# Fp8 overflow guard moved one FFN pass earlier, and the tensor engine's FFN pass loop unrolled

A Trainium2 kernel in raw Bass, reviewed for correctness before it was run.

## The reference

~~~python
import numpy as np
import jax
import jax.numpy as jnp
def _softmax(x, axis=-1):
    return jax.nn.softmax(x, axis=axis)
def _gelu(x):
    return jax.nn.gelu(x, approximate=True)
def _silu(x):
    return jax.nn.silu(x)
def _sigmoid(x):
    return jax.nn.sigmoid(x)
def _layernorm(x, axis=-1, eps=1e-05):
    m = jnp.mean(x, axis=axis, keepdims=True)
    v = jnp.var(x, axis=axis, keepdims=True)
    return (x - m) / jnp.sqrt(v + eps)
def _scatter_add(tgt, idx, src, axis=0):
    return tgt.at[idx].add(src)
def _segment_sum(src, seg, n):
    return jax.ops.segment_sum(src, seg, n)
kernel_name = 'mk_hybrid_d1_jaxref_r8_7be352'
def setup_inputs(seed: int=0):
    np.random.seed(seed)
    _w = jnp.asarray
    def _L0_attn_a_setup():
        import jax, jax.numpy as jnp
        import numpy as np
        HIDDEN = 256
        KEY = 256
        EPS = 1e-05
        key = jax.random.key(seed)
        k1, k2, k3 = jax.random.split(key, 3)
        B, S = (4, 256)
        x = jax.random.normal(k1, (B, S, HIDDEN), dtype=jnp.float32)
        bq = 1.0 / np.sqrt(HIDDEN)
        qkv = jax.random.uniform(k2, (HIDDEN, KEY * 3), minval=-bq, maxval=bq, dtype=jnp.float32)
        bo = 1.0 / np.sqrt(KEY)
        o_proj = jax.random.uniform(k3, (KEY, HIDDEN), minval=-bo, maxval=bo, dtype=jnp.float32)
        gamma = jnp.ones((HIDDEN,), dtype=jnp.float32)
        beta = jnp.zeros((HIDDEN,), dtype=jnp.float32)
        return {'x': x, 'qkv': qkv, 'o_proj': o_proj, 'gamma': gamma, 'beta': beta}
    _L0_attn_a_in = _L0_attn_a_setup()
    def _L0_attn_b_setup():
        import jax, jax.numpy as jnp
        import numpy as np
        T, B, H, N2 = (512, 2, 256, 8)
        def _s4d_kernel(log_dt, A_real_log, A_imag, C_re, C_im, L):
            dt = jnp.exp(log_dt)[:, None]
            A = -jnp.exp(A_real_log) + 1j * A_imag
            dtA = A * dt
            C = (C_re + 1j * C_im) * (jnp.exp(dtA) - 1.0) / A
            vander = jnp.exp(dtA[:, :, None] * jnp.arange(L))
            return 2.0 * jnp.einsum('hn,hnl->hl', C, vander).real
        key = jax.random.key(seed)
        k1, k2, k3, k4, k5 = jax.random.split(key, 5)
        x = jax.random.normal(k1, (T, B, H), dtype=jnp.float32)
        D_param = jax.random.normal(k2, (H,), dtype=jnp.float32)
        u = jax.random.uniform(k3, (H,), dtype=jnp.float32)
        log_dt = u * (jnp.log(0.1) - jnp.log(0.001)) + jnp.log(0.001)
        A_real_log = jnp.full((H, N2), jnp.log(0.5), dtype=jnp.float32)
        A_imag = jnp.broadcast_to(np.pi * jnp.arange(N2, dtype=jnp.float32), (H, N2))
        C_re = jax.random.normal(k4, (H, N2), dtype=jnp.float32)
        C_im = jax.random.normal(k5, (H, N2), dtype=jnp.float32)
        return {'x': x, 'D_param': D_param, 'log_dt': log_dt, 'A_real_log': A_real_log, 'A_imag': A_imag, 'C_re': C_re, 'C_im': C_im}
    _L0_attn_b_in = _L0_attn_b_setup()
    def _L0_ffn_setup():
        import jax, jax.numpy as jnp
        import numpy as np
        B, S, H, I = (1, 64, 256, 768)
        def _quantized_matmul(x, w, scale):
            wq = w.astype(jnp.float8_e4m3fn).astype(x.dtype)
            y = jnp.einsum('bsi,io->bso', x, wq)
            return y * scale
        key = jax.random.key(seed)
        ks = jax.random.split(key, 7)
        return {'x': jax.random.normal(ks[0], (B, S, H), dtype=jnp.float32), 'gate_w': jax.random.normal(ks[1], (H, I), dtype=jnp.float32) * 0.02, 'up_w': jax.random.normal(ks[2], (H, I), dtype=jnp.float32) * 0.02, 'down_w': jax.random.normal(ks[3], (I, H), dtype=jnp.float32) * 0.02, 'gate_scale': jax.random.uniform(ks[4], (I,), dtype=jnp.float32, minval=0.5, maxval=1.5), 'up_scale': jax.random.uniform(ks[5], (I,), dtype=jnp.float32, minval=0.5, maxval=1.5), 'down_scale': jax.random.uniform(ks[6], (H,), dtype=jnp.float32, minval=0.5, maxval=1.5)}
    _L0_ffn_in = _L0_ffn_setup()
    _d = {'L0_attn_a_x': _L0_attn_a_in['x'], 'L0_attn_a_qkv': _L0_attn_a_in['qkv'], 'L0_attn_a_o_proj': _L0_attn_a_in['o_proj'], 'L0_attn_a_gamma': _L0_attn_a_in['gamma'], 'L0_attn_a_beta': _L0_attn_a_in['beta'], 'L0_attn_b_D_param': _L0_attn_b_in['D_param'], 'L0_attn_b_log_dt': _L0_attn_b_in['log_dt'], 'L0_attn_b_A_real_log': _L0_attn_b_in['A_real_log'], 'L0_attn_b_A_imag': _L0_attn_b_in['A_imag'], 'L0_attn_b_C_re': _L0_attn_b_in['C_re'], 'L0_attn_b_C_im': _L0_attn_b_in['C_im'], 'L0_ffn_gate_w': _L0_ffn_in['gate_w'], 'L0_ffn_up_w': _L0_ffn_in['up_w'], 'L0_ffn_down_w': _L0_ffn_in['down_w'], 'L0_ffn_gate_scale': _L0_ffn_in['gate_scale'], 'L0_ffn_up_scale': _L0_ffn_in['up_scale'], 'L0_ffn_down_scale': _L0_ffn_in['down_scale']}
    _x0 = _d['L0_attn_a_x']
    _d['L0_attn_a_x'] = jax.random.normal(jax.random.fold_in(jax.random.key(seed), 1), (2, 512, 256), dtype=_x0.dtype)
    del _x0
    return _d
def reference(L0_attn_a_x, L0_attn_a_qkv, L0_attn_a_o_proj, L0_attn_a_gamma, L0_attn_a_beta, L0_attn_b_D_param, L0_attn_b_log_dt, L0_attn_b_A_real_log, L0_attn_b_A_imag, L0_attn_b_C_re, L0_attn_b_C_im, L0_ffn_gate_w, L0_ffn_up_w, L0_ffn_down_w, L0_ffn_gate_scale, L0_ffn_up_scale, L0_ffn_down_scale):
    def _L0_attn_a_ref(x, qkv, o_proj, gamma, beta):
        import jax, jax.numpy as jnp
        import numpy as np
        HIDDEN = 256
        KEY = 256
        EPS = 1e-05
        residual = x
        mu = jnp.mean(x, axis=-1, keepdims=True)
        var = jnp.mean((x - mu) ** 2, axis=-1, keepdims=True)
        x_norm = (x - mu) / jnp.sqrt(var + EPS) * gamma + beta
        q = x_norm @ qkv[:, :KEY]
        k = x_norm @ qkv[:, KEY:2 * KEY]
        v = x_norm @ qkv[:, 2 * KEY:]
        scale = 1.0 / jnp.sqrt(jnp.float32(KEY))
        scores = jnp.einsum('bsk,btk->bst', q, k) * scale
        S_len = x.shape[1]
        causal = jnp.tril(jnp.ones((S_len, S_len), dtype=bool))
        scores = jnp.where(causal[None], scores, -jnp.inf)
        attn = jax.nn.softmax(scores, axis=-1)
        out = attn @ v
        out = out @ o_proj
        return out + residual
    def _L0_attn_b_ref(x, D_param, log_dt, A_real_log, A_imag, C_re, C_im):
        import jax, jax.numpy as jnp
        import numpy as np
        T, B, H, N2 = (512, 2, 256, 8)
        def _s4d_kernel(log_dt, A_real_log, A_imag, C_re, C_im, L):
            dt = jnp.exp(log_dt)[:, None]
            A = -jnp.exp(A_real_log) + 1j * A_imag
            dtA = A * dt
            C = (C_re + 1j * C_im) * (jnp.exp(dtA) - 1.0) / A
            vander = jnp.exp(dtA[:, :, None] * jnp.arange(L))
            return 2.0 * jnp.einsum('hn,hnl->hl', C, vander).real
        seq_len = x.shape[0]
        residual = x * D_param
        xb = jnp.transpose(x, (1, 2, 0))
        k = _s4d_kernel(log_dt, A_real_log, A_imag, C_re, C_im, seq_len)
        n = 2 * seq_len
        k_f = jnp.fft.rfft(k, n=n)
        x_f = jnp.fft.rfft(xb, n=n)
        out = jnp.fft.irfft(x_f * k_f, n=n)[..., :seq_len]
        return jnp.transpose(out, (2, 0, 1)) + residual
    def _L0_ffn_ref(x, gate_w, up_w, down_w, gate_scale, up_scale, down_scale):
        import jax, jax.numpy as jnp
        import numpy as np
        B, S, H, I = (1, 64, 256, 768)
        def _quantized_matmul(x, w, scale):
            wq = w.astype(jnp.float8_e4m3fn).astype(x.dtype)
            y = jnp.einsum('bsi,io->bso', x, wq)
            return y * scale
        gate = jax.nn.silu(_quantized_matmul(x, gate_w, gate_scale))
        up = _quantized_matmul(x, up_w, up_scale)
        fuse = gate * up
        return _quantized_matmul(fuse, down_w, down_scale)
    x = L0_attn_a_x
    x = x + _L0_attn_a_ref(_layernorm(x, axis=-1), L0_attn_a_qkv, L0_attn_a_o_proj, L0_attn_a_gamma, L0_attn_a_beta)
    x = x + _L0_ffn_ref(_layernorm(x, axis=-1), L0_ffn_gate_w, L0_ffn_up_w, L0_ffn_down_w, L0_ffn_gate_scale, L0_ffn_up_scale, L0_ffn_down_scale)
    x = x + _L0_attn_b_ref(_layernorm(x, axis=-1), L0_attn_b_D_param, L0_attn_b_log_dt, L0_attn_b_A_real_log, L0_attn_b_A_imag, L0_attn_b_C_re, L0_attn_b_C_im)
    x = x + _L0_ffn_ref(_layernorm(x, axis=-1), L0_ffn_gate_w, L0_ffn_up_w, L0_ffn_down_w, L0_ffn_gate_scale, L0_ffn_up_scale, L0_ffn_down_scale)
    return x
_drawn_inputs = setup_inputs
def setup_inputs(seed=0):
    import zlib
    import numpy as np
    out = dict(_drawn_inputs(seed))
    spreads = {'L0_attn_a_gamma': (1.0, 0.6),
     'L0_attn_a_beta': (0.0, 0.529),
     'L0_attn_b_A_real_log': (-0.6931471824645996, 0.6)}
    factors = {'L0_ffn_gate_scale': 6.029,
     'L0_ffn_up_scale': 6.994,
     'L0_ffn_down_scale': 6.831,
     'L0_attn_b_log_dt': 29.568,
     'L0_attn_b_A_imag': 46.624,
     'L0_attn_b_C_re': 26.36,
     'L0_attn_b_C_im': 44.736}
    for name, (base, spread) in spreads.items():
        noise = np.random.default_rng([zlib.crc32(name.encode()), seed]).standard_normal(out[name].shape)
        drawn = base * np.exp(spread * noise) if base else spread * noise
        out[name] = jnp.asarray(drawn.astype(out[name].dtype))
    for name, factor in factors.items():
        out[name] = (out[name] * factor).astype(out[name].dtype)
    return out
~~~

## The kernel before

This version passed the check below.

Parts that the change does not touch are left out, as marked.

~~~python
from contextlib import ExitStack
import numpy as np
import concourse.bass as bass
from concourse import mybir
F32 = mybir.dt.float32
F16 = mybir.dt.float16
BF16 = mybir.dt.bfloat16
U32 = mybir.dt.uint32
I32 = mybir.dt.int32
ALU = mybir.AluOpType
ACT = mybir.ActivationFunctionType
AX_X = mybir.AxisListType.X
P = 128
EPS = 1e-5
MASKED = -3.0e38
WARM_UP = 14
ROUND = 1.5 * 2.0**23
FP8_LARGEST = 464.0
LOG2E = float(np.float32(np.log2(np.e)))
LN2_HI = 0.693145751953125
LN2_LO = float(np.log(2.0) - LN2_HI)
TWO_PI = [6.28125, 0.0019340515136718750, float(2 * np.pi - 6.28125 - 0.0019340515136718750)]
PI_BELOW = float(np.nextafter(np.float32(np.pi), np.float32(0)))
def hybrid_layer(nc, x, qkv, o_proj, gamma, beta, d_param, log_dt, a_real_log, a_imag, c_re, c_im,
                 gate_w, up_w, down_w, gate_scale, up_scale, down_scale, out):
    B, S, H = x.shape
    KEY = qkv.shape[1] // 3
    I = gate_w.shape[1]
    N = a_imag.shape[1]
    T = S // P
    C = H // P
    M = I // P
    K = B * T
    HN = C * N
    assert KEY == H and C == 2 and T == 4 and B == 2 and H * 2 == 512
    ctx = ExitStack()
    with ctx:
        def sb(name, shape, dt=F32):
            return ctx.enter_context(nc.sbuf_tensor(name, shape, dt))
        def sem(name):
            return ctx.enter_context(nc.semaphore(name))
# ... lines 42 to 72 left out
        largest = sb("largest", [P, 4])
        beyond = sb("beyond", [P, 4])
        down_scale_all = sb("down_scale_all", [P, H])
        ident = sb("ident", [P, P])
# ... lines 77 to 101 left out
        FUSED = 4
        fused = sb("fused", [P, FUSED, S])
        f_head = sb("f_head", [P, M, S], F16)
        f_tail = sb("f_tail", [P, M, S], F16)
        s4d_in = sb("s4d_in", [P, 4, HN])
        e_in = sb("e_in", [P, HN + C])
        s4d = sb("s4d", [P, 40, HN + C])
        two_k = sb("two_k", [P, HN + C], I32)
        taps = sb("taps", [P, 2, C])
        taps_all = sb("taps_all", [P, 2, H])
        x_lag = sb("x_lag", [P, T, H])
        x2_lag = sb("x2_lag", [P, T, H])
        psum = ctx.enter_context(nc.psum_tensor("psum", [P, 8, 512], F32))
        taps_dram = nc.dram_tensor("taps_dram", (2, H), F32)
        x_loaded = [sem(f"x_loaded{n}") for n in range(K // 2)]
        q_loaded, k_loaded, v_loaded, wo_loaded = sem("q_loaded"), sem("k_loaded"), sem("v_loaded"), sem("wo_loaded")
        params_loaded, scales_loaded = sem("params_loaded"), sem("scales_loaded")
        a_loaded, c_loaded = sem("a_loaded"), sem("c_loaded")
        w_loaded = [sem("gate_loaded"), sem("up_loaded"), sem("down_loaded")]
        down_scale_loaded = sem("down_scale_loaded")
        taps_stored, taps_loaded, out_stored = sem("taps_stored"), sem("taps_loaded"), sem("out_stored")
        pool_step = sem("pool_step")
        ident_ready, consts_ready = sem("ident_ready"), sem("consts_ready")
        params_turned, params_ready = sem("params_turned"), sem("params_ready")
        scales_turned, scales_ready = sem("scales_turned"), sem("scales_ready")
        dve_step = sem("dve_step")
        stats_ready = [sem(f"stats_ready{n}") for n in range(4)]
        rstd_ready = [sem(f"rstd_ready{n}") for n in range(4)]
        shift_ready = [None] + [sem(f"shift_ready{n}") for n in (1, 2, 3)]
        z2_ready = sem("z2_ready")
        z_ready, z_turned = sem("z_ready"), sem("z_turned")
        xn_by_act, xn_by_dve = sem("xn_by_act"), sem("xn_by_dve")
        w_turned_pe, w_turned_ready = sem("w_turned_pe"), sem("w_turned_ready")
        wqk_made, wvo_made, wqk_ready, wvo_ready = sem("wqk_made"), sem("wvo_made"), sem("wqk_ready"), sem("wvo_ready")
        g_made, g_by_act, g_by_dve = sem("g_made"), sem("g_by_act"), sem("g_by_dve")
        v_made, v_by_act, v_by_dve = sem("v_made"), sem("v_by_act"), sem("v_by_dve")
        x_plus_ready = sem("x_plus_ready")
        scores_made, max_ready, probs_ready = sem("scores_made"), sem("max_ready"), sem("probs_ready")
        probs_turned, probs_cols_ready = sem("probs_turned"), sem("probs_cols_ready")
        attn_made, x1_ready = sem("attn_made"), sem("x1_ready")
        squares_ready, norms_made, norms_read = sem("squares_ready"), sem("norms_made"), sem("norms_read")
        x_plus_scales_ready = sem("x_plus_scales_ready")
        beyond_ready, beyond_summed = sem("beyond_ready"), sem("beyond_summed")
        fit_ready, bound_squared, bound_ready = sem("fit_ready"), sem("bound_squared"), sem("bound_ready")
        grid_ready, gate_up_ready, down_ready = sem("grid_ready"), sem("gate_up_ready"), sem("down_ready")
        h_ready = [sem("h_first_ready"), sem("h_second_ready")]
        h_turned, h_head_ready, h_tail_ready = sem("h_turned"), sem("h_head_ready"), sem("h_tail_ready")
        gate_made, up_made, gated_ready = sem("gate_made"), sem("up_made"), sem("gated_ready")
        fused_ready, f_head_ready = sem("fused_ready"), sem("f_head_ready")
        f_tail_by_pool, f_tail_by_dve = sem("f_tail_by_pool"), sem("f_tail_by_dve")
        down_made, down_read = sem("down_made"), sem("down_read")
        x2_by_pool, x2_by_dve, x3_ready, lag_ready, x4_by_pool, x4_by_dve = sem("x2_by_pool"), sem("x2_by_dve"), sem("x3_ready"), sem("lag_ready"), sem("x4_by_pool"), sem("x4_by_dve")
        tanh_in, tanh_out, trig_in, trig_out, magnitude_ready, taps_ready = sem("tanh_in"), sem("tanh_out"), sem("trig_in"), sem("trig_out"), sem("magnitude_ready"), sem("taps_ready")
        POOL_TAILS = (1, 3, 4)
        DVE_TAILS = tuple(m for m in range(M) if m not in POOL_TAILS)
        BANK_WT, BANK_WQK, BANK_WVO, BANK_PARAMS, BANK_SCALES, BANK_NORMS = [4, 5, 3], 2, 3, 7, 4, 5
        BANK_Z = [[0, 1], [4, 5]]
        BANK_G = [[6, 7], [0, 1]]
        BANK_V = [[2, 3], [4, 5]]
        BANK_S, BANK_PT, BANK_O = [6, 7], [2, 3], [0, 1]
        raws = (gate_raw, up_raw, down_raw)
        def flat(tensor):
            return tensor[:].rearrange("p c n -> p (c n)")
        BANK_H, BANK_GATE, BANK_UP, BANK_DOWN = [4, 5], [6, 2], [7, 3], [0, 1]
        x_tiles = x.rearrange("b (t p) h -> p (b t) h", p=P)
        out_tiles = out.rearrange("b (t p) h -> p (b t) h", p=P)
        tile_of = [(b, t) for b in range(B) for t in range(T)]
        block = ctx.enter_context(nc.Block())
        @block.sync
        def _(sp):
            def load_x(n):
                sp.dma_start(x_in[:, 2 * n:2 * n + 2, :], x_tiles[:, 2 * n:2 * n + 2, :]).then_inc(x_loaded[n], 16)
            def load_chunks(to, array, loaded):
                sp.dma_start(to, array.rearrange("(c p) n -> p c n", p=P)).then_inc(loaded, 16)
            def load_rows(to, vectors, loaded):
                at = 0
                for vector in vectors:
                    n = vector.shape[0] // P
                    sp.dma_start(to[at:at + n, :], vector.rearrange("(m p) -> m p", p=P)).then_inc(loaded, 16)
                    at += n
            load_x(0)
            load_chunks(qkv_sb[:, :, 0:KEY], qkv[:, 0:KEY], q_loaded)
            load_x(1)
            load_chunks(qkv_sb[:, :, KEY:2 * KEY], qkv[:, KEY:2 * KEY], k_loaded)
            load_rows(param_rows, (gamma, beta, log_dt, d_param), params_loaded)
# ... lines 187 to 195 left out
            sp.wait_ge(taps_ready, 1)
            with nc.allow_non_contiguous_dma(reason="256 taps, one per partition"):
                for k in range(2):
                    sp.dma_start(taps_dram.ap()[k].rearrange("(c p) -> p c", p=P), taps[:, k, :]).then_inc(taps_stored, 16)
# ... lines 200 to 212 left out
        def _(pool):
# ... lines 214 to 226 left out
            load_s4d(1, a_imag, a_loaded)
            def inverse_std(n, k, count=1, twice=False, negative_mean=False):
                pool.wait_ge(stats_ready[n], k + count)
                factor, eps = (1.0 + EPS, EPS * EPS) if twice else (1.0, EPS)
# ... lines 231 to 301 left out
            for k in range(0, K, 2):
                inverse_std(0, k, 2, twice=True)
                if k == T - 2:
                    load_s4d(2, c_re, c_loaded)
# ... lines 306 to 334 left out
            for part in pieces:
                mark(pool.tensor_tensor(flat(down_q)[:, part], flat(down_raw)[:, part], grid[2][:, part], ALU.subtract))
            inverse_std(1, 0, 2, negative_mean=True)
            pool.wait_ge(bound_squared, 1)
            pool.tensor_tensor(bound[:, 4, :], bound[:, 3, :], pos_half[:], ALU.pow).then_inc(bound_ready, 1)
            taps_begin()
            inverse_std(1, 2, 2, negative_mean=True)
            pool.wait_ge(fit_ready, 1)
            for m in range(M):
                pool.tensor_scalar(down16[:, m, :], down_q[:, m, :], bound[:, 6, m:m + 1], 1.0, ALU.mult,
                                   ALU.mult).then_inc(down_ready, 1)
            inverse_std(1, T, 2, negative_mean=True)
            taps_middle()
            inverse_std(1, T + 2, 2, negative_mean=True)
            taps_end()
            def tail(n, m):
# ... lines 351 to 364 left out
            for n in range(2 * B):
                first = T * (n - 1)
                if n in (1, 2):
# ... lines 368 to 376 left out
                    if n == 2:
                        add_lag(2)
                        add_lag(3)
                        tail(n, POOL_TAILS[0])
                    inverse_std(3, first, 2, negative_mean=True)
                    tail(n, POOL_TAILS[1])
                    inverse_std(3, first + 2, 2)
# ... lines 384 to 394 left out
        def _(act):
            def turned(w):
                act.wait_ge(w_turned_pe, w + 1)
                act.activation(w_turned[:, w, :, :].rearrange("p c n -> p (c n)"), psum[:, BANK_WT[w], :],
                               ACT.Copy).then_inc(w_turned_ready, 1)
            def xn_chunk(b):
                act.wait_ge(params_ready, 1)
                act.wait_ge(z_turned, C * b + 1)
                act.activation(xn_cols[:, b, 0, :], psum[:, BANK_Z[b][0], :], ACT.Identity, scale=gammas[:, 0:1],
                               bias=betas[:, 0:1]).then_inc(xn_by_act, 1)
            def g_part(b):
                act.wait_ge(g_made, C * b + 1)
                act.activation(g_cols[:, b, 0, :], psum[:, BANK_G[b][0], :], ACT.Copy,
                               scale=float(KEY) ** -0.5).then_inc(g_by_act, 1)
            def v_part(b):
                act.wait_ge(v_made, 2 * b + 1)
                act.activation(v_rows[:, b, 0:2, :].rearrange("p t n -> p (t n)"), psum[:, BANK_V[b][0], :],
                               ACT.Copy).then_inc(v_by_act, 1)
            turned(0)
            turned(1)
            xn_chunk(0)
            act.wait_ge(wqk_made, 1)
            act.activation(wqk[:].rearrange("p c n -> p (c n)"), psum[:, BANK_WQK, :], ACT.Copy).then_inc(wqk_ready, 1)
            act.wait_ge(tanh_in, 1)
            act.activation(s4d[:, 3, :], s4d[:, 2, :], ACT.Tanh, scale=0.5).then_inc(tanh_out, 1)
            turned(2)
            g_part(0)
            act.wait_ge(wvo_made, 1)
            act.activation(wvo[:].rearrange("p c n -> p (c n)"), psum[:, BANK_WVO, :], ACT.Copy).then_inc(wvo_ready, 1)
            xn_chunk(1)
            act.wait_ge(trig_in, 1)
# ... lines 426 to 429 left out
            act.wait_ge(scales_turned, 1)
            act.activation(scales[:], psum[:, BANK_SCALES, 0:2 * M], ACT.Copy).then_inc(scales_ready, 1)
            def square_weights(w):
                act.wait_ge(w_loaded[w], 16)
# ... lines 434 to 443 left out
            def exp_scores(k):
                W = P * (k % T + 1)
                act.wait_ge(max_ready, k + 1)
                if k >= 2:
                    act.wait_ge(probs_turned, k - 1)
                act.activation(probs[:, k % 2, 0:W], psum[:, BANK_S[k % 2], 0:W], ACT.Exp,
                               bias=neg_max[:, k:k + 1], accum_out=row_sum[:, k:k + 1]).then_inc(probs_ready, 1)
            def copy_probs(k):
                W = P * (k % T + 1)
                act.wait_ge(probs_turned, k + 1)
                if k >= 2:
                    act.wait_ge(attn_made, k - 1)
                act.activation(probs_cols[:, k % 2, 0:W], psum[:, BANK_PT[k % 2], 0:W],
                               ACT.Copy).then_inc(probs_cols_ready, 1)
            def copy_h(n):
                for c in range(C):
                    act.wait_ge(h_turned, C * n + c + 1)
                    act.activation(h_head[:, c, :], psum[:, BANK_H[c], :], ACT.Copy).then_inc(h_head_ready, 1)
            square_weights(0)
            exp_scores(0)
# ... lines 464 to 481 left out
            def gate(n, m):
                act.wait_ge(gate_made, M * n + m + 1)
                act.activation(gated[:, m % 2, :], psum[:, BANK_GATE[m % 2], :], ACT.Silu,
                               scale=gate_scales[:, m:m + 1]).then_inc(gated_ready, 1)
            for n in range(2 * B):
# ... lines 487 to 489 left out
                for m in range(M):
# ... lines 491 to 493 left out
                    act.activation(f_head[:, m, :], fused[:, m % FUSED, :], ACT.Copy).then_inc(f_head_ready, 1)
                    if n == 0 and m in (1, 2):
                        for k in range(T + 2 * (m - 1), T + 2 * m):
                            normalise(1, k, x1)
                    if n == 1 and m == 2:
                        for t in range(T):
                            act.wait_ge(shift_ready[2], t + 1)
                            act.activation(x_lag[:, t, :], x2[:, t, :], ACT.Identity, scale=rstd[:, 2, t:t + 1],
                                           bias=neg_mean_rstd[:, 2, t:t + 1]).then_inc(z2_ready, 1)
                    if n in (1, 2) and m == 3:
                        for k in range(T * (n - 1), T * (n - 1) + 2):
                            normalise(3, k, x3)
        @block.vector
        def _(dve):
# ... lines 508 to 534 left out
            dve.wait_ge(params_turned, 1)
            dve.tensor_copy(params[:], psum[:, BANK_PARAMS, 0:4 * C]).then_inc(params_ready, 1)
            def xn_chunk(b):
                dve.wait_ge(params_ready, 1)
                dve.wait_ge(z_turned, C * b + 2)
                dve.tensor_scalar(xn_cols[:, b, 1, :], psum[:, BANK_Z[b][1], :], gammas[:, 1:2], betas[:, 1:2],
                                  ALU.mult, ALU.add).then_inc(xn_by_dve, 1)
            def g_chunk(b):
                dve.wait_ge(g_made, C * b + 2)
                dve.tensor_scalar(g_cols[:, b, 1, :], psum[:, BANK_G[b][1], :], float(KEY) ** -0.5, None,
                                  ALU.mult).then_inc(g_by_dve, 1)
            def v_half(b):
                dve.wait_ge(v_made, 2 * b + 2)
                dve.tensor_copy(v_rows[:, b, 2:4, :].rearrange("p t n -> p (t n)"),
                                psum[:, BANK_V[b][1], :]).then_inc(v_by_dve, 1)
            W2 = HN + C
            st = lambda n, w=HN: s4d[:, n, 0:w]
# ... lines 552 to 562 left out
            def exp_finish():
                dve.wait_ge(tanh_in, 1)
                dve.wait_ge(tanh_out, 1)
                step(dve.tensor_scalar(st(4, W2), st(3, W2), -1.0, 1.0, ALU.mult, ALU.add))
                step(dve.reciprocal(st(5, W2), st(4, W2)))
                step(dve.scalar_tensor_tensor(out=st(6, W2), in0=st(3, W2), scalar=1.0, in1=st(5, W2), op0=ALU.add, op1=ALU.mult))
                step(dve.tensor_tensor(st(7, W2), st(6, W2), two_k[:].bitcast(F32), ALU.mult))
                for c in range(C):
                    dt = s4d[:, 7, HN + c:HN + c + 1]
                    cs = slice(N * c, N * c + N)
                    dve.tensor_scalar(s4d[:, 8, cs], s4d[:, 7, cs], dt, -1.0, ALU.mult, ALU.mult)
                    step(dve.tensor_scalar(s4d[:, 13, cs], s4d_in[:, 1, cs], dt, None, ALU.mult))
            def reduce_angle():
                step(dve.tensor_scalar(st(14), st(13), 1.0 / (2.0 * np.pi), ROUND, ALU.mult, ALU.add))
                step(dve.tensor_scalar(st(14), st(14), -ROUND, None, ALU.add))
                for part in TWO_PI:
                    step(dve.scalar_tensor_tensor(out=st(13), in0=st(14), scalar=-part, in1=st(13), op0=ALU.mult, op1=ALU.add))
                dve.tensor_scalar(st(9), st(13), -PI_BELOW, PI_BELOW, ALU.max, ALU.min).then_inc(trig_in, 1)
            def magnitude():
                w, a = s4d_in[:, 1, :], st(7)
                mark(dve.tensor_tensor(st(27), a, a, ALU.mult))
                mark(dve.tensor_tensor(st(28), w, w, ALU.mult))
                dve.wait_ge(trig_out, 1)
                step(dve.tensor_scalar(st(15), st(10), -1.0, 1.0, ALU.mult, ALU.add))
                mark(dve.reciprocal(st(16), st(15)))
                step(dve.tensor_tensor(st(28), st(27), st(28), ALU.add))
                dve.reciprocal(st(29), st(28))
                dve.scalar_tensor_tensor(out=st(17), in0=st(10), scalar=2.0, in1=st(16), op0=ALU.mult,
                                         op1=ALU.mult).then_inc(magnitude_ready, 1)
            def weight_grid(w):
                dve.wait_ge(w_loaded[w], 16)
                step(dve.tensor_scalar(grid[w][:].bitcast(U32), flat(raws[w]).bitcast(U32), 0x7F800000, None, ALU.bitwise_and))
                dve.tensor_scalar(grid[w][:], grid[w][:], 2.0**-6, 1.5 * 2.0**20, ALU.max, ALU.mult).then_inc(grid_ready, 1)
            def largest_weight(w):
                rounded = (gate16, up16, down_q)[w]
                mark(dve.tensor_reduce(largest[:, w:w + 1], flat(rounded), AX_X, ALU.max, apply_absolute_value=True))
            def mark_beyond():
                settle()
                step(dve.tensor_reduce(largest[:, 3:4], largest[:, 0:3], AX_X, ALU.max))
                dve.tensor_scalar(beyond[:, 0:1], largest[:, 3:4], FP8_LARGEST, None, ALU.is_gt).then_inc(beyond_ready, 1)
            def void_beyond():
                dve.wait_ge(beyond_summed, 1)
                step(dve.tensor_scalar(beyond[:, 1:2], psum[:, BANK_H[0], 0:1], 0.0, 3e38, ALU.is_gt, ALU.mult))
                step(dve.tensor_scalar(beyond[:, 2:3], beyond[:, 1:2], 3e38, None, ALU.mult))
                step(dve.tensor_tensor(beyond[:, 3:4], beyond[:, 2:3], beyond[:, 2:3], ALU.subtract))
                step(dve.tensor_scalar(down_scale_all[:], down_scale_all[:], beyond[:, 3:4], None, ALU.add))
            def read_norms():
                dve.wait_ge(norms_made, 1)
                mark(dve.tensor_scalar(bound[:, 0, :], psum[:, BANK_NORMS, 0:M], 2.26, 5e-4, ALU.mult, ALU.add))
                dve.tensor_scalar(bound[:, 1, :], psum[:, BANK_NORMS, M:2 * M], 2.26, 5e-4, ALU.mult,
                                  ALU.add).then_inc(norms_read, 1)
            def bound_gate_up():
                dve.wait_ge(norms_read, 1)
                dve.wait_ge(scales_ready, 1)
                mark(dve.tensor_tensor(bound[:, 2, :], gate_scales, up_scales, ALU.mult))
                settle()
                mark(dve.tensor_tensor(bound[:, 2, :], bound[:, 2, :], bound[:, 2, :], ALU.mult))
                mark(dve.tensor_tensor(bound[:, 1, :], bound[:, 1, :], bound[:, 0, :], ALU.mult))
                settle()
                dve.scalar_tensor_tensor(out=bound[:, 3, :], in0=bound[:, 1, :], scalar=65536.0, in1=bound[:, 2, :],
                                         op0=ALU.mult, op1=ALU.mult).then_inc(bound_squared, 1)
            def fit_powers():
                dve.wait_ge(bound_ready, 1)
                step(dve.tensor_scalar(bound[:, 5, :].bitcast(U32), bound[:, 4, :].bitcast(U32), 0x7F800000, None, ALU.bitwise_and))
                step(dve.tensor_scalar(bound[:, 6, :], bound[:, 5, :], 2.0**-80, 2.0**-14, ALU.max, ALU.mult))
                step(dve.reciprocal(bound[:, 7, :], bound[:, 6, :]))
                dve.tensor_tensor(up_scales_fit[:], up_scales, bound[:, 7, :], ALU.mult).then_inc(fit_ready, 1)
            def h_tails(n):
                for c in range(C):
                    dve.wait_ge(h_head_ready, C * n + c + 1)
                    dve.tensor_tensor(h_tail[:, c, :], psum[:, BANK_H[c], :], h_head[:, c, :],
                                      ALU.subtract).then_inc(h_tail_ready, 1)
            def row_max(k):
                dve.wait_ge(scores_made, k + 1)
                dve.tensor_reduce(neg_max[:, k:k + 1], psum[:, BANK_S[k % 2], 0:P * (k % T + 1)], AX_X, ALU.max,
                                  negate=True).then_inc(max_ready, 1)
            def attention_out(k):
                dve.wait_ge(probs_ready, k + 1)
                step(dve.reciprocal(inv_sum[:, k:k + 1], row_sum[:, k:k + 1]))
                dve.wait_ge(attn_made, k + 1)
                dve.wait_ge(x_plus_ready, k + 1)
                dve.scalar_tensor_tensor(out=x1[:, k, :], in0=psum[:, BANK_O[k % 2], 0:H], scalar=inv_sum[:, k:k + 1],
                                         in1=x_plus[:, k, :], op0=ALU.mult, op1=ALU.add).then_inc(x1_ready, 1)
                dve.wait_ge(x1_ready, k + 1)
                tile_stats(1, [k], x1)
# ... lines 648 to 676 left out
            def ffn_scale(j):
                k, t = j % K, j % T
                dve.wait_ge(down_made, j // 2 + 1)
                dve.tensor_tensor(scaled_down[:, k, :], psum[:, BANK_DOWN[t // 2], H * (t % 2):H * (t % 2) + H],
                                  down_scale_all[:], ALU.mult).then_inc(down_read, 1)
            def x2_stats(tiles):
# ... lines 683 to 704 left out
                    dve.scalar_tensor_tensor(out=x3[:, k, :], in0=normed[:, k, :], scalar=rstd[:, 2, k:k + 1],
                                             in1=x2_lag[:, t, :] if b else x2[:, k, :], op0=ALU.mult,
                                             op1=ALU.add).then_inc(x3_ready, 1)
            def norm_rows(k):
                dve.wait_ge(rstd_ready[3], k + 1)
                dve.tensor_scalar(h_rows[:, k % T, :], x3[:, k, :], mean_var[:, 3, k, 0:1], rstd[:, 3, k:k + 1],
                                  ALU.subtract, ALU.mult).then_inc(h_ready[1], 1)
            def fuse(n, m):
                i = M * n + m
                dve.wait_ge(gated_ready, i + 1)
                dve.wait_ge(up_made, i + 1)
                if i >= FUSED and (m - FUSED) % M in POOL_TAILS:
                    dve.wait_ge(f_tail_by_pool, len(POOL_TAILS) * ((i - FUSED) // M) + POOL_TAILS.index((m - FUSED) % M) + 1)
                dve.scalar_tensor_tensor(out=fused[:, m % FUSED, :], in0=psum[:, BANK_UP[m % 2], :],
                                         scalar=up_scales_fit[:, m:m + 1], in1=gated[:, m % 2, :],
                                         op0=ALU.mult, op1=ALU.mult).then_inc(fused_ready, 1)
            def tail(n, m):
                dve.wait_ge(f_head_ready, M * n + m + 1)
                dve.tensor_tensor(f_tail[:, m, :], fused[:, m % FUSED, :], f_head[:, m, :],
                                  ALU.subtract).then_inc(f_tail_by_dve, 1)
            for n in range(2 * B):
                if n >= 1:
                    h_tails(n)
                    for j in range(T * (n - 1), T * n):
                        ffn_scale(j)
                if n in (1, 2):
                    tiles = list(range(T * (n - 1), T * n))
                    first, second = tiles[:2], tiles[2:]
                    add_x1(tiles[1])
                    x2_stats(first)
                    fuse(n, 0)
                    x2_stats(second)
                    fuse(n, 1)
                    tail(n, 0)
                    s4d_begin(first)
                    s4d_end(first)
                    fuse(n, 2)
                    x3_stats(first)
                    s4d_begin(second)
                    fuse(n, 3)
                    s4d_end(second)
                    tail(n, 2)
                    x3_stats(second)
                    fuse(n, 4)
                    fuse(n, 5)
                    for k in second:
                        norm_rows(k)
                    tail(n, 5)
                else:
                    for m in range(M):
                        fuse(n, m)
                        if m in DVE_TAILS:
                            tail(n, m)
                        if n == 0 and m == 3:
                            dve.wait_ge(gate_up_ready, 2)
                            largest_weight(0)
                        if n == 0 and m == 4:
                            largest_weight(1)
                        if n == 3 and m == 3:
                            void_beyond()
                    if n == 0:
                        dve.wait_ge(down_ready, M)
                        largest_weight(2)
                        mark_beyond()
            def add_x3(t):
                k = T + t
                dve.wait_ge(down_read, K + k + 1)
                dve.tensor_tensor(x4[:, k, :], scaled_down[:, k, :], x3[:, k, :], ALU.add).then_inc(x4_by_dve, 1)
            for t in (1, 3):
                ffn_scale(3 * T + t - 1)
                ffn_scale(3 * T + t)
                add_x3(t)
        @block.tensor
        def _(pe):
            def column(bank, start, width):
                return psum[:, bank, start:start + width]
            pe.wait_ge(ident_ready, 1)
            for n in range(WARM_UP):
                pe.transpose(column(BANK_NORMS, 0, P), ident[:], ident[:])
            def turn_w(w, loaded):
                pe.wait_ge(loaded, 16)
                for kc in range(C):
                    for c in range(C):
                        last = pe.transpose(column(BANK_WT[w], kc * H + c * P, P),
                                            qkv_sb[:, c, w * KEY + kc * P:w * KEY + kc * P + P], ident[:])
                last.then_inc(w_turned_pe, 1)
            def fold(bank, left, right):
                for c in range(C):
                    for kc in range(C):
                        last = pe.matmul(column(bank, c * H, H), w_turned[:, left, kc, c * P:c * P + P], right(kc),
                                         start=(kc == 0), stop=(kc == C - 1))
                return last
            def turn_z(b):
                for t in range(T):
                    pe.wait_ge(z_ready, T * b + t + 1)
                    for c in range(C):
                        turned = pe.transpose(column(BANK_Z[b][c], t * P, P), normed[:, T * b + t, c * P:c * P + P], ident[:])
                        if t == T - 1:
                            turned.then_inc(z_turned, 1)
            def make_g(b):
                pe.wait_ge(xn_by_act, b + 1)
                pe.wait_ge(xn_by_dve, b + 1)
# ... lines 807 to 832 left out
            def scores(k):
# ... lines 834 to 843 left out
                W = P * (i + 1)
                for j in range(C):
                    pe.matmul(column(BANK_S[k % 2], 0, W), g_cols[:, b, j, i * P:i * P + P], xn_cols[:, b, j, 0:W],
                              start=(j == 0), stop=(j == C - 1))
                pe.matmul(column(BANK_S[k % 2], i * P, P), ident16[:], mask[:], start=False, stop=True,
                          skip_group_check=True).then_inc(scores_made, 1)
            def turn_probs(k):
                pe.wait_ge(probs_ready, k + 1)
# ... lines 852 to 871 left out
            def channel_norms():
# ... lines 873 to 879 left out
                last.then_inc(norms_made, 1)
            def turn_h(n, half, first=False):
                pe.wait_ge(h_ready[half], n * 2 + 2)
                if not first:
                    pe.wait_ge(h_tail_ready, n * C)
                for c in range(C):
                    for t in (2 * half, 2 * half + 1):
                        last = pe.transpose(column(BANK_H[c], t * P, P), h_rows[:, t, c * P:c * P + P], ident[:])
                    if half == 1:
                        last.then_inc(h_turned, 1)
# ... lines 890 to 897 left out
            scores(1)
            turn_probs(0)
            pe.wait_ge(scales_ready, 1)
            make_v(1)
            for k in range(2, K):
                scores(k)
                turn_probs(k - 1)
                if k == 4:
                    channel_norms()
                attend(k - 2)
            turn_probs(K - 1)
            attend(K - 2)
            pe.wait_ge(norms_read, 1)
            turn_h(0, 0, first=True)
            turn_h(0, 1, first=True)
            attend(K - 1)
            pe.wait_ge(gate_up_ready, 2)
            def gate_up(n, m):
                for w, banks, made, read in ((gate16, BANK_GATE, gate_made, gated_ready), (up16, BANK_UP, up_made, fused_ready)):
                    if m >= 2:
                        pe.wait_ge(read, n * M + (m - 1))
                    for part, ready in ((h_head, h_head_ready), (h_tail, h_tail_ready)):
                        for c in range(C):
                            if m == 0 and w is gate16:
                                pe.wait_ge(ready, n * C + (c + 1))
                            last = pe.matmul(column(banks[m % 2], 0, S), w[:, c, m * P:m * P + P], part[:, c, :],
                                             start=(part is h_head and c == 0), stop=(part is h_tail and c == C - 1))
                    last.then_inc(made, 1)
            def down(n, m):
                if m in POOL_TAILS:
                    pe.wait_ge(f_tail_by_pool, n * len(POOL_TAILS) + (POOL_TAILS.index(m) + 1))
                else:
                    pe.wait_ge(f_tail_by_dve, n * len(DVE_TAILS) + (DVE_TAILS.index(m) + 1))
                pe.wait_ge(down_ready, m + 1)
                for t in range(T):
                    for part in (f_head, f_tail):
                        last = pe.matmul(column(BANK_DOWN[t // 2], H * (t % 2), H), part[:, m, t * P:t * P + P],
                                         down16[:, m, :], start=(m == 0 and t % 2 == 0 and part is f_head),
                                         stop=(m == M - 1 and part is f_tail), skip_group_check=True)
                    if m == M - 1 and t % 2:
                        last.then_inc(down_made, 1)
            LAG = 3
            def ffn_pass(n, sum_beyond=False):
                for m in range(M):
                    gate_up(n, m)
                    if sum_beyond and m == 1:
                        pe.wait_ge(beyond_ready, 1)
                        pe.matmul(column(BANK_H[0], 0, 1), ones[:], beyond[:, 0:1], start=True,
                                  stop=True).then_inc(beyond_summed, 1)
                    if m >= LAG:
                        down(n, m - LAG)
            with pe.Fori(0, 2 * B - 1) as n:
                ffn_pass(n)
                turn_h(n + 1, 0)
                down(n, M - 3)
                turn_h(n + 1, 1)
                down(n, M - 2)
                down(n, M - 1)
            ffn_pass(2 * B - 1, sum_beyond=True)
            for m in range(M - LAG, M):
                down(2 * B - 1, m)
_INS = ['x', 'qkv', 'o_proj', 'gamma', 'beta', 'd_param', 'log_dt', 'a_real_log', 'a_imag', 'c_re', 'c_im',
        'gate_w', 'up_w', 'down_w', 'gate_scale', 'up_scale', 'down_scale']
def kernel(L0_attn_a_x, L0_attn_a_qkv, L0_attn_a_o_proj, L0_attn_a_gamma, L0_attn_a_beta, L0_attn_b_D_param,
           L0_attn_b_log_dt, L0_attn_b_A_real_log, L0_attn_b_A_imag, L0_attn_b_C_re, L0_attn_b_C_im, L0_ffn_gate_w,
           L0_ffn_up_w, L0_ffn_down_w, L0_ffn_gate_scale, L0_ffn_up_scale, L0_ffn_down_scale):
    import concourse.bacc as bacc
    from concourse.bass_utils import run_bass_kernel_spmd
    given = (L0_attn_a_x, L0_attn_a_qkv, L0_attn_a_o_proj, L0_attn_a_gamma, L0_attn_a_beta, L0_attn_b_D_param,
             L0_attn_b_log_dt, L0_attn_b_A_real_log, L0_attn_b_A_imag, L0_attn_b_C_re, L0_attn_b_C_im, L0_ffn_gate_w,
             L0_ffn_up_w, L0_ffn_down_w, L0_ffn_gate_scale, L0_ffn_up_scale, L0_ffn_down_scale)
    nc = bacc.Bacc("TRN2", target_bir_lowering=False, num_devices=1)
    arrays, aps = {}, []
    for name, value in zip(_INS, given):
        array = np.ascontiguousarray(value)
        arrays[f"in_{name}"] = array
        aps.append(nc.dram_tensor(f"in_{name}", array.shape, mybir.dt.from_np(array.dtype), kind="ExternalInput").ap())
    out = nc.dram_tensor("out", arrays["in_x"].shape, F32, kind="ExternalOutput").ap()
    hybrid_layer(nc, *aps, out)
    result = run_bass_kernel_spmd(nc, [arrays], core_ids=[0])
    return result.results[0]["out"]
~~~

## The change

The kernel adds a NaN to `down_scale_all` when a rounded weight exceeds the fp8 range, as the reference's cast would yield. The change applies this during pass 2 rather than pass 3, so that both batches of the second FFN (outputs `j` = 8 to 15) get the poisoned scale, not only the last one. The summing matmul borrows `BANK_H[0]`, which is used again for the next pass's transposes, so a new semaphore `beyond_read` holds the tensor engine until the vector engine has read the sum. The `Fori` becomes a Python loop so that pass 2 can be told apart.

~~~diff
--- before.py
+++ after.py
@@ -140,9 +140,9 @@
         probs_turned, probs_cols_ready = sem("probs_turned"), sem("probs_cols_ready")
         attn_made, x1_ready = sem("attn_made"), sem("x1_ready")
         squares_ready, norms_made, norms_read = sem("squares_ready"), sem("norms_made"), sem("norms_read")
         x_plus_scales_ready = sem("x_plus_scales_ready")
-        beyond_ready, beyond_summed = sem("beyond_ready"), sem("beyond_summed")
+        beyond_ready, beyond_summed, beyond_read = sem("beyond_ready"), sem("beyond_summed"), sem("beyond_read")
         fit_ready, bound_squared, bound_ready = sem("fit_ready"), sem("bound_squared"), sem("bound_ready")
         grid_ready, gate_up_ready, down_ready = sem("grid_ready"), sem("gate_up_ready"), sem("down_ready")
         h_ready = [sem("h_first_ready"), sem("h_second_ready")]
         h_turned, h_head_ready, h_tail_ready = sem("h_turned"), sem("h_head_ready"), sem("h_tail_ready")
@@ -601,9 +601,11 @@
                 step(dve.tensor_reduce(largest[:, 3:4], largest[:, 0:3], AX_X, ALU.max))
                 dve.tensor_scalar(beyond[:, 0:1], largest[:, 3:4], FP8_LARGEST, None, ALU.is_gt).then_inc(beyond_ready, 1)
             def void_beyond():
                 dve.wait_ge(beyond_summed, 1)
-                step(dve.tensor_scalar(beyond[:, 1:2], psum[:, BANK_H[0], 0:1], 0.0, 3e38, ALU.is_gt, ALU.mult))
+                dve.tensor_scalar(beyond[:, 1:2], psum[:, BANK_H[0], 0:1], 0.0, 3e38, ALU.is_gt,
+                                  ALU.mult).then_inc(beyond_read, 1)
+                dve.wait_ge(beyond_read, 1)
                 step(dve.tensor_scalar(beyond[:, 2:3], beyond[:, 1:2], 3e38, None, ALU.mult))
                 step(dve.tensor_tensor(beyond[:, 3:4], beyond[:, 2:3], beyond[:, 2:3], ALU.subtract))
                 step(dve.tensor_scalar(down_scale_all[:], down_scale_all[:], beyond[:, 3:4], None, ALU.add))
             def read_norms():
@@ -743,8 +745,10 @@
                     s4d_begin(second)
                     fuse(n, 3)
                     s4d_end(second)
                     tail(n, 2)
+                    if n == 2:
+                        void_beyond()
                     x3_stats(second)
                     fuse(n, 4)
                     fuse(n, 5)
                     for k in second:
@@ -759,10 +763,8 @@
                             dve.wait_ge(gate_up_ready, 2)
                             largest_weight(0)
                         if n == 0 and m == 4:
                             largest_weight(1)
-                        if n == 3 and m == 3:
-                            void_beyond()
                     if n == 0:
                         dve.wait_ge(down_ready, M)
                         largest_weight(2)
                         mark_beyond()
@@ -936,25 +938,28 @@
                                          stop=(m == M - 1 and part is f_tail), skip_group_check=True)
                     if m == M - 1 and t % 2:
                         last.then_inc(down_made, 1)
             LAG = 3
-            def ffn_pass(n, sum_beyond=False):
+            def ffn_pass(n):
                 for m in range(M):
                     gate_up(n, m)
-                    if sum_beyond and m == 1:
+                    if n == 2 and m == 1:
                         pe.wait_ge(beyond_ready, 1)
                         pe.matmul(column(BANK_H[0], 0, 1), ones[:], beyond[:, 0:1], start=True,
                                   stop=True).then_inc(beyond_summed, 1)
                     if m >= LAG:
                         down(n, m - LAG)
-            with pe.Fori(0, 2 * B - 1) as n:
+            for n in range(2 * B):
                 ffn_pass(n)
+                if n == 2 * B - 1:
+                    break
+                if n == 2:
+                    pe.wait_ge(beyond_read, 1)
                 turn_h(n + 1, 0)
                 down(n, M - 3)
                 turn_h(n + 1, 1)
                 down(n, M - 2)
                 down(n, M - 1)
-            ffn_pass(2 * B - 1, sum_beyond=True)
             for m in range(M - LAG, M):
                 down(2 * B - 1, m)
 _INS = ['x', 'qkv', 'o_proj', 'gamma', 'beta', 'd_param', 'log_dt', 'a_real_log', 'a_imag', 'c_re', 'c_im',
         'gate_w', 'up_w', 'down_w', 'gate_scale', 'up_scale', 'down_scale']
~~~

## The check

The check is the build for the chip, then a run in the instruction-level simulator with its race detector on. The run must end, and the outputs must be finite and agree with the reference within bounds. The ways it can end:

A. it passes
B. a data race: two accesses to the same memory (SBUF, PSUM or DRAM) that nothing orders, a PSUM bank conflict among them
C. a semaphore race: a wait that different increments can meet, or an increment or clear that is not ordered with a wait and can change what the wait sees
D. deadlock or hang: instructions wait on each other for ever, whether the build finds the cycle, the simulator stops, or the run times out
E. NaN or inf turns up in an output or on the way
F. wrong values: finite, but they differ from the reference by more than the check allows
G. a read of memory that was never written or still holds another tile's data, or an access out of bounds
H. the build refuses the kernel: no space, an operand or instruction that the hardware rules do not allow, or a check of the builder such as low-precision accumulation
I. the chip stops the program with an error

## The review, before the run

**PSUM bank 4 (`BANK_H[0]`), the riskiest place.** The old sum ran in the last pass, when no later transposes needed the bank. Now `turn_h(3, 0)` follows it.

- Before the sum: ACT's `copy_h(2)` and DVE's `h_tails(2)` read the bank. In `gate_up(2, 0)` PE waits `pe.wait_ge(ready, n * C + (c + 1))` for both parts and both chunks. `h_head_ready` and `h_tail_ready` therefore reach 6 before the sum is issued at m == 1, so both readers have finished.
- Sum to read: the matmul increments `beyond_summed`, and `void_beyond` opens with `dve.wait_ge(beyond_summed, 1)`.
- Read to reuse: the PSUM read itself carries `.then_inc(beyond_read, 1)`. PE executes `pe.wait_ge(beyond_read, 1)` before `turn_h(3, 0)`. The increment sits on the reading instruction, so it signals completion of the read.
- Written bits: the sum has `start=True`, which the Trainium skill's page on PSUM says clears bits over the bank and not data. Nothing accumulates in bank 4 in pass 2, and the later transposes write their columns anew. Gate, up and down use banks 6, 2, 7, 3, 0 and 1.

**Deadlock.** PE's sum waits for `beyond_ready`, which `mark_beyond` posts at the end of DVE pass 0. DVE reaches `void_beyond` after `fuse(2, 3)` and `tail(2, 2)`. `fuse(2, 3)` needs `up_made` at 16, which PE posts after the sum, so `beyond_summed` is already there. PE reaches the `beyond_read` wait after `gate_up(2, 5)`, which needs `fused_ready` at 16, and `down(2, 2)`, which needs `f_tail_by_dve` at 8. DVE supplies both before `void_beyond`. That function needs nothing further from PE, so there is no cycle. Pool's later `inverse_std(3, first + 2, 2)` is only delayed.

**Semaphore counts.** `beyond_ready`, `beyond_summed` and `beyond_read` each get one increment and every wait is for 1. `void_beyond` is called once: the branch `n in (1, 2)` guards it with `n == 2`, and the old call is removed. The first operation leaves the `dve_step` count, and its dependent now waits on `beyond_read`. The following three still use `step`. One more semaphore brings the listed total to roughly a hundred, below the 256 on the core, of which some are reserved.

**Unrolled loop.** `range(2 * B)` runs passes 0 to 3. Pass 3 breaks before `turn_h`, and the trailing loop issues `down(3, 3..5)`. This is the old dynamic order. Thresholds such as `n * M + (m - 1)` become constants with the same values. `gate_up(n + 1, 0)` still follows `down(n, 4)` and `down(n, 5)`, whose tail waits cover the last gate and up reads. `down(n + 1, 0)` still waits for a DVE tail issued after the previous pass's `ffn_scale` calls.

**`down_scale_all`.** In the visible code only DVE uses it after loading. `ffn_scale(4..7)` reads it early in pass 2, then `void_beyond` rewrites it and settles, and `ffn_scale(8..15)` reads it in pass 3 and after. No settle removed from pass 3 is needed by `add_x3`, which has its own `down_read` wait.

**`beyond`.** PE reads column 0 while DVE writes columns 1 to 3, so they do not overlap. Column 0 was written in pass 0. `ones` and the matmul's shapes are unchanged.

**Numerics.** The inputs' FFN weights are about 0.02 in spread, so the flag is 0. The chain gives 0, 0, 0 - 0 = 0, and the scale is unchanged. NaN cannot arise from it.

The place that deserves least trust is the reuse of bank 4 between the sum and `turn_h(3, 0)`. Lines left out could also hold another reader of `down_scale_all`, though the visible flow gives no sign of one.

Chances: A 94%, B 2%, C 0.5%, D 1.5%, E 0.5%, F 0.5%, G 0.3%, H 0.5%, I 0.2%.

Forecast: A.

## The result

The version passed the check. It also gave the right result on a Trainium2 chip.

## An earlier try

An earlier version of this change failed with a data race:

~~~text
PsumBankConflict: PSUM bank conflict (core 0): PE WRITE(psum) and the earlier DVE READ(psum) both use PSUM bank 4, partitions 0-31, and nothing orders them: the earlier instruction is DVE instruction #208 and engine PE is only synchronized with DVE instructions through #207. Two engines may not access one 2048-byte PSUM bank within the same 32-partition quadrant at the same time, reads included and whether or not their bytes overlap (here partitions 0-127 on DVE and 0-127 on PE): the bank is one single-ported RAM per partition and the hardware does not arbitrate. On trn2 the NEFF runs to completion and NRT reports TRAINIUM_NC_ERROR_TYPE_PSUM_COLLISION (NRT_EXEC_COMPLETED_WITH_ERR, code 1004), a colliding read can return corrupted data and a colliding Activation or DVE write is mostly dropped; measured for every pairing of a PE write, an Activation read or write and a DVE read or write in one block, clean across quadrants and across banks. Order the two with a semaphore wait, or put them on different banks. (neuron-cc's scheduler fences such pairs, in a pass concourse does not run; Tile serializes the accesses to each PSUM bank.)
[cut]
~~~

From that version to this one:

~~~diff
--- before.py
+++ after.py
@@ -135,19 +135,19 @@
         wqk_made, wvo_made, wqk_ready, wvo_ready = sem("wqk_made"), sem("wvo_made"), sem("wqk_ready"), sem("wvo_ready")
         g_made, g_by_act, g_by_dve = sem("g_made"), sem("g_by_act"), sem("g_by_dve")
         v_made, v_by_act, v_by_dve = sem("v_made"), sem("v_by_act"), sem("v_by_dve")
         x_plus_ready = sem("x_plus_ready")
         scores_made, max_ready, probs_ready = sem("scores_made"), sem("max_ready"), sem("probs_ready")
         probs_turned, probs_cols_ready = sem("probs_turned"), sem("probs_cols_ready")
         attn_made, x1_ready = sem("attn_made"), sem("x1_ready")
         squares_ready, norms_made, norms_read = sem("squares_ready"), sem("norms_made"), sem("norms_read")
         x_plus_scales_ready = sem("x_plus_scales_ready")
-        beyond_ready, beyond_summed = sem("beyond_ready"), sem("beyond_summed")
+        beyond_ready, beyond_summed, beyond_read = sem("beyond_ready"), sem("beyond_summed"), sem("beyond_read")
         fit_ready, bound_squared, bound_ready = sem("fit_ready"), sem("bound_squared"), sem("bound_ready")
         grid_ready, gate_up_ready, down_ready = sem("grid_ready"), sem("gate_up_ready"), sem("down_ready")
         h_ready = [sem("h_first_ready"), sem("h_second_ready")]
         h_turned, h_head_ready, h_tail_ready = sem("h_turned"), sem("h_head_ready"), sem("h_tail_ready")
         gate_made, up_made, gated_ready = sem("gate_made"), sem("up_made"), sem("gated_ready")
         fused_ready, f_head_ready = sem("fused_ready"), sem("f_head_ready")
         f_tail_by_pool, f_tail_by_dve = sem("f_tail_by_pool"), sem("f_tail_by_dve")
         down_made, down_read = sem("down_made"), sem("down_read")
         x2_by_pool, x2_by_dve, x3_ready, lag_ready, x4_by_pool, x4_by_dve = sem("x2_by_pool"), sem("x2_by_dve"), sem("x3_ready"), sem("lag_ready"), sem("x4_by_pool"), sem("x4_by_dve")
@@ -596,19 +596,21 @@
             def largest_weight(w):
                 rounded = (gate16, up16, down_q)[w]
                 mark(dve.tensor_reduce(largest[:, w:w + 1], flat(rounded), AX_X, ALU.max, apply_absolute_value=True))
             def mark_beyond():
                 settle()
                 step(dve.tensor_reduce(largest[:, 3:4], largest[:, 0:3], AX_X, ALU.max))
                 dve.tensor_scalar(beyond[:, 0:1], largest[:, 3:4], FP8_LARGEST, None, ALU.is_gt).then_inc(beyond_ready, 1)
             def void_beyond():
                 dve.wait_ge(beyond_summed, 1)
-                step(dve.tensor_scalar(beyond[:, 1:2], psum[:, BANK_H[0], 0:1], 0.0, 3e38, ALU.is_gt, ALU.mult))
+                dve.tensor_scalar(beyond[:, 1:2], psum[:, BANK_H[0], 0:1], 0.0, 3e38, ALU.is_gt,
+                                  ALU.mult).then_inc(beyond_read, 1)
+                dve.wait_ge(beyond_read, 1)
                 step(dve.tensor_scalar(beyond[:, 2:3], beyond[:, 1:2], 3e38, None, ALU.mult))
                 step(dve.tensor_tensor(beyond[:, 3:4], beyond[:, 2:3], beyond[:, 2:3], ALU.subtract))
                 step(dve.tensor_scalar(down_scale_all[:], down_scale_all[:], beyond[:, 3:4], None, ALU.add))
             def read_norms():
                 dve.wait_ge(norms_made, 1)
                 mark(dve.tensor_scalar(bound[:, 0, :], psum[:, BANK_NORMS, 0:M], 2.26, 5e-4, ALU.mult, ALU.add))
                 dve.tensor_scalar(bound[:, 1, :], psum[:, BANK_NORMS, M:2 * M], 2.26, 5e-4, ALU.mult,
                                   ALU.add).then_inc(norms_read, 1)
             def bound_gate_up():
@@ -944,18 +946,20 @@
                         pe.wait_ge(beyond_ready, 1)
                         pe.matmul(column(BANK_H[0], 0, 1), ones[:], beyond[:, 0:1], start=True,
                                   stop=True).then_inc(beyond_summed, 1)
                     if m >= LAG:
                         down(n, m - LAG)
             for n in range(2 * B):
                 ffn_pass(n)
                 if n == 2 * B - 1:
                     break
+                if n == 2:
+                    pe.wait_ge(beyond_read, 1)
                 turn_h(n + 1, 0)
                 down(n, M - 3)
                 turn_h(n + 1, 1)
                 down(n, M - 2)
                 down(n, M - 1)
             for m in range(M - LAG, M):
                 down(2 * B - 1, m)
 _INS = ['x', 'qkv', 'o_proj', 'gamma', 'beta', 'd_param', 'log_dt', 'a_real_log', 'a_imag', 'c_re', 'c_im',
         'gate_w', 'up_w', 'down_w', 'gate_scale', 'up_scale', 'down_scale']
~~~

## Which parts matter

Each of these was run through the same check:

- the change without its part at lines 605 to 605 (from `step(dve.tensor_scalar(beyond[:, 1:2], psum[:, BANK_H[0], 0:1], 0.0, 3`) of the kernel before: deadlocked ("DeadlockException: Deadlock detected! / simulate(): machine quiescent with 32 timeline(s) still parked — deadlock: /   core 0 I-1068: parked on SemWait { wait: SyncWait { sync_type: semaphore, id: 179, ant_name: Some("h_head_ready"), wait_mode: sem_ge_imm, wait_value: Some(7), wait_reg: None }, receive_overhead_ns: 7 }")
- the change without its part at lines 949 to 956 (from `with pe.Fori(0, 2 * B - 1) as n:`) of the kernel before: was refused by the build ("ValueError: Cannot take boolean of RuntimeValue at compile time! Try & or | instead /   line 978, in kernel: hybrid_layer(nc, *aps, out) /   line 779, in hybrid_layer: @block.tensor")

## Why

**Bank 4 between the sum and the next transposes.** `BANK_H[0]` is bank 4. The sum writes column 0 of it in pass 2, DVE reads it in `void_beyond`, and `turn_h(3, 0)` then writes columns 0 to 255 of the same bank on all partitions.

One wait that `turn_h` already had, `pe.wait_ge(h_tail_ready, n * C)`, asks for 6 at n = 3. DVE reaches 6 at the start of pass 2, long before `void_beyond`. The last DVE tail that PE waits for before this point is `tail(2, 2)`, through `down(2, 2)` with `f_tail_by_dve` at 6 + 2 = 8, and that stands just ahead of `void_beyond`.

The earlier try had no wait on the read itself and failed: the simulator reported a PE write against an earlier DVE read of bank 4, with PE synchronised one DVE instruction short of the read. Two lines close the gap. The reading instruction carries `ALU.mult).then_inc(beyond_read, 1)`, and PE issues `pe.wait_ge(beyond_read, 1)` before `turn_h(n + 1, 0)`. The old placement in the last pass did not need this, since no `turn_h` followed it.

**The increment and the wait belong together.** In the run without the change at the old `step(...)` line, PE's wait stands after `ffn_pass(2)` and before `turn_h(3, 0)`, and nothing increments `beyond_read`. DVE can finish pass 2, because PE posted all of pass 2's gate and up results before that wait. Later in DVE's code, `h_tails(3)` waits for `h_head_ready` at 3 · 2 + 1 = 7. That needs ACT's copy, which needs `h_turned`, which PE would post in `turn_h(3, 1)`. So DVE waits for ACT, ACT for PE, and PE for an increment that never comes. The printed wait value of 7 fits; the message does not name the engine.

**Why the new wait does not itself deadlock.** PE reaches it after `gate_up(2, 5)` and `down(2, 2)`, which need `fused_ready` at 16 and `f_tail_by_dve` at 8. DVE posts both before `void_beyond`. PE's sum comes at m == 1, before `up_made` reaches 16, which `fuse(2, 3)` needs. Had the PE wait stood directly after the sum, PE would never issue `gate_up(2, 2)`, DVE would stop at `fuse(2, 2)`, and both would hang (not run).

**The unrolled loop.** With `pe.Fori` put back, the build refused with "Cannot take boolean of RuntimeValue at compile time!". `if n == 2 and m == 1` takes the truth of a run-time counter. The Python `range` makes `n` an ordinary integer; the order of passes and the thresholds stay as they were.

**DVE's own dependence.** The first operation no longer goes through `step`. `dve.wait_ge(beyond_read, 1)` now guards the next read of `beyond[:, 1:2]`. The Trainium skill, "VectorE: DVE Perf Modes", says consecutive VectorE instructions do not make such a read safe. Dropping only that wait is not run; the part left out restored `step`.

**Not settled.** Finite outputs mean the flag was 0, since a set flag would have made `ffn_scale(8..15)` give NaN. The guard's NaN path, and the wider reach it gains by moving a pass earlier, are not run.

## On a chip

The version gave the right result on a Trainium2 chip, but one run covers only the timings and inputs it met, and with the flag at 0 the NaN path stayed untested there too (from the code). The Trainium skill, "PSUM — Partial Sum Buffer", says colliding reads can return wrong data even without the error being raised, so freedom from the bank 4 conflict rests on the `beyond_read` wait and the race detector more than on one right output.

## The review in hindsight

The forecast was right, and it named the place that the earlier try had failed on. The deciding step was "Read to reuse": "the PSUM read itself carries `.then_inc(beyond_read, 1)`", paired with PE's wait before `turn_h(3, 0)`. The deadlock count, with 16 for `up_made` and `fused_ready` and 8 for `f_tail_by_dve`, then showed that the new wait is placed late enough on PE and that DVE needs nothing more from PE to meet it.

One step was left undone. The review did not work out whether the older waits already ordered the read: `h_tail_ready` at 6 is met at the start of pass 2, and the last DVE tail PE waits for stands just before `void_beyond`. That would have shown that `beyond_read` is needed and not merely present. It also closed the numerics with a flag of 0 without adding that the guard's own effect would therefore go untested.

## What to carry to other kernels

When a PSUM bank is borrowed for a short result and the borrowing moves to an earlier pass, list the next access to that bank by another engine and check that its waits cover the borrower's last read, not just the bank's usual readers. Put the increment on the reading instruction and the wait before the next writer, and check with numbers that the reader can be reached before the writer's engine stops. Where code must act on one trip only, a Python `if` on a run-time loop counter is refused by the build; a Python loop gives a plain integer.
